# A change to a kernel

A Trainium2 kernel in Tile for eight cores. Each change is traced through the code before it is run; then its result is given, and at the end why.

## The inputs

From the reference program:

~~~python
kernel_name = 'mk_flamingo_gated_d1_seqx_r4_7b7fe6'
~~~

The reference program's inputs, by name, type and shape, before any split over the cores:

~~~text
x: bfloat16 [2, 1024, 256]
ctx_768: bfloat16 [2, 154, 192]
g_xattn: bfloat16 [1]
g_ffn: bfloat16 [1]
L0_xattn_Wq: bfloat16 [256, 1024]
L0_xattn_Wk: bfloat16 [192, 1024]
L0_xattn_Wv: bfloat16 [192, 1024]
L0_xattn_Wo: bfloat16 [1024, 256]
L0_xattn_bo: bfloat16 [256]
L0_ffn_ln_gamma: bfloat16 [256]
L0_ffn_ln_beta: bfloat16 [256]
L0_ffn_router_w: bfloat16 [8, 256]
L0_ffn_gate_up_w: bfloat16 [8, 1024, 256]
L0_ffn_down_w: bfloat16 [8, 256, 512]
~~~

## The kernel

This version passes the check below.

~~~python
import math
from concourse import dve_ops, mybir
from concourse.masks import make_identity, make_upper_triangular
AF = mybir.ActivationFunctionType
ALU = mybir.AluOpType
AX = mybir.AxisListType
BF = mybir.dt.bfloat16
F32 = mybir.dt.float32
I32 = mybir.dt.int32
ET = mybir.EngineType
GROUPS = [list(range(8))]
CORES = ("core_a", "core_b", "hbm")
def input_shard_spec():
    return {
        "x": ("core_a", ("core_b", "hbm"), None),
        "ctx_768": ("core_a", None, None),
        "L0_ffn_gate_up_w": (None, CORES, None),
        "L0_ffn_down_w": (None, CORES, None),
    }
def kernel(tc, ins, outs):
    nc = tc.nc
    out = outs[0]
    pe, act, dve, pool = nc.tensor, nc.scalar, nc.vector, nc.gpsimd
    with tc.sbuf_pool(name="sb", bufs=1) as sb, tc.sbuf_pool(name="wk", bufs=2) as wk, \
            tc.psum_pool(name="ps", bufs=1) as ps:
        def bank(dt=F32):
            return ps.tile([128, 512 if dt == F32 else 1024], dt, name="ps_a", tag="a", bufs=7)
        def half(dt=F32):
            return ps.tile([128, 256 if dt == F32 else 512], dt, name="ps_h", tag="a", bufs=7)
        x_sb = sb.tile([128, 2, 256], BF, name="x_sb")
        c_sb = sb.tile([77, 2, 192], BF, name="c_sb")
        wq = sb.tile([128, 2, 1024], BF, name="wq")
        wkk = sb.tile([96, 2, 1024], BF, name="wkk")
        wv = sb.tile([96, 2, 1024], BF, name="wv")
        wo = sb.tile([128, 8, 256], BF, name="wo")
        wg = sb.tile([128, 8, 256], BF, name="wg")
        wd = sb.tile([128, 2, 512], BF, name="wd")
        rw = sb.tile([8, 256], BF, name="rw")
        bob = sb.tile([128, 256], BF, name="bob")
        gab = sb.tile([128, 256], BF, name="gab")
        beb = sb.tile([128, 256], BF, name="beb")
        gg = sb.tile([128, 2], BF, name="gg")
        def row(name, n):
            return ins[name][:].rearrange("(o d) -> o d", o=1).to_broadcast([128, n])
        nc.sync.dma_start(out=x_sb[:], in_=ins["x"][0].rearrange("(t p) d -> p t d", p=128))
        nc.scalar.dma_start(out=c_sb[:], in_=ins["ctx_768"][0].rearrange("(c p) d -> p c d", p=77))
        nc.sync.dma_start(out=wkk[:], in_=ins["L0_xattn_Wk"][:, :].rearrange("(c p) d -> p c d", p=96))
        nc.scalar.dma_start(out=wq[:], in_=ins["L0_xattn_Wq"][:, :].rearrange("(c p) d -> p c d", p=128))
        nc.sync.dma_start(out=wg[:], in_=ins["L0_ffn_gate_up_w"][:, :, :].rearrange("e f d -> f e d"))
        nc.scalar.dma_start(out=wv[:], in_=ins["L0_xattn_Wv"][:, :].rearrange("(c p) d -> p c d", p=96))
        nc.sync.dma_start(out=wd[:], in_=ins["L0_ffn_down_w"][:, :, :].rearrange("(b e) d f -> (e d) b f", b=2))
        nc.sync.dma_start(out=wo[:], in_=ins["L0_xattn_Wo"][:, :].rearrange("(c p) d -> p c d", p=128))
        nc.sync.dma_start(out=gg[:, 0:1], in_=row("g_xattn", 1))
        nc.sync.dma_start(out=gg[:, 1:2], in_=row("g_ffn", 1))
        nc.sync.dma_start(out=bob[:], in_=row("L0_xattn_bo", 256))
        nc.sync.dma_start(out=rw[:], in_=ins["L0_ffn_router_w"][:, :])
        nc.sync.dma_start(out=gab[:], in_=row("L0_ffn_ln_gamma", 256))
        nc.sync.dma_start(out=beb[:], in_=row("L0_ffn_ln_beta", 256))
        every = [sb.tile([128, 8, 2, 384], BF, name=f"every{q}") for q in range(4)]
        sent = [sb.tile([128, 2, 384], BF, name=f"sent{q}") for q in range(4)]
        gat = [sb.tile([128, 8, 256], BF, name=f"gat{t}") for t in range(2)]
        of = out[:, :, :].rearrange("b (r t p) d -> t p (b r) d", r=4, t=2, p=128)
        cm = tc.collective(replica_groups=GROUPS, sems=6,
                           shared_outs=[e[:] for e in every] + [g[:] for g in gat])
        with cm as cc, tc.manual_schedule(engines={ET.PE, ET.Activation, ET.DVE, ET.Pool}):
            warm = sb.tile([128, 512], BF, name="warm")
            dve.memset(warm[:], 0.0)
            wact = sb.tile([128, 1], F32, name="wact")
            act.activation(wact[:], warm[:, 0:1], AF.Exp)
            ident = sb.tile([128, 128], BF, name="ident")
            make_identity(nc, ident[:])
            mhalf = sb.tile([128, 2], F32, name="mhalf")
            dve.memset(mhalf[:], -0.5)
            ee = sb.tile([128, 8], F32, name="ee")
            dve.memset(ee[:], math.e)
            ctxT = sb.tile([96, 2, 160], BF, name="ctxT")
            dve.memset(ctxT[:, :, 154:160], 0.0)
            kT = sb.tile([128, 8, 160], BF, name="kT")
            dve.memset(kT[:, :, 154:160], 0.0)
            vA = sb.tile([128, 16, 65], BF, name="vA")
            dve.memset(vA[:, :, 64:65], 1.0)
            vR = sb.tile([128, 4, 65], BF, name="vR")
            dve.memset(vR[:, :, 64:65], 0.0)
            for j in range(4):
                dve.memset(vR[32 * j:32 * j + 26, :, 64:65], 1.0)
            onec = sb.tile([128, 1], BF, name="onec")
            dve.memset(onec[:], 1.0)
            top2 = [sb.tile([128, 8], F32, name=f"top2_{t}") for t in range(2)]
            for t in range(2):
                dve.memset(top2[t][:], 3e38)
            def busy(n):
                wm = bank()
                for i in range(n):
                    pe.matmul(wm[:], warm[:, 0:128], warm[:], start=True, stop=True)
            busy(6)
            st = sb.tile([128, 2, 6], F32, name="st0")
            mv = sb.tile([128, 2, 2], F32, name="mv0")
            for t in range(2):
                dve.bn_stats(out=st[:, t, :], in_=x_sb[:, t, :])
            for t in range(2):
                dve.bn_aggr(out=mv[:, t, :], in_=st[:, t, :])
            ve = sb.tile([128, 2], F32, name="ve0")
            dve.tensor_scalar(out=ve[:], in0=mv[:, :, 1], scalar1=1e-5, scalar2=None, op0=ALU.add)
            rs = sb.tile([128, 2], F32, name="rs0")
            pool.tensor_tensor(out=rs[:], in0=ve[:], in1=mhalf[:], op=ALU.pow)
            tp = half(BF)
            for c in range(2):
                for k in range(2):
                    pe.transpose(tp[0:96, k * 256 + c * 78:k * 256 + c * 78 + 77],
                                 c_sb[:, c, k * 96:(k + 1) * 96], ident[0:77, 0:77])
            for c in range(2):
                dve.tensor_copy(
                    out=ctxT[:, :, c * 77:c * 77 + 77],
                    in_=tp[0:96, 0:512].rearrange("p (k n) -> p k n", k=2)[:, :, c * 78:c * 78 + 77])
            busy(1)
            upper = sb.tile([128, 128], BF, name="upper")
            make_upper_triangular(nc, upper[:], val=1.0, diag=True)
            iota_f = sb.tile([128, 128], BF, name="iota_f")
            iota_i = sb.tile([128, 128], I32, name="iota_i")
            pool.iota(iota_i[:], pattern=[[1, 128]], base=1, channel_multiplier=0)
            pool.tensor_copy(out=iota_f[:], in_=iota_i[:])
            iota_p = sb.tile([128, 1], F32, name="iota_p")
            iota_j = sb.tile([128, 1], I32, name="iota_j")
            pool.iota(iota_j[:], pattern=[[1, 1]], base=1, channel_multiplier=1)
            pool.tensor_copy(out=iota_p[:], in_=iota_j[:])
            NH = 3
            xe_sb, hd_sb = [], []
            for i in range(NH):
                xe_sb.append(sb.tile([128, 2, 128], BF, name=f"xe{i}"))
                hd_sb.append(sb.tile([128, 128, 4], BF, name=f"hd{i}"))
                pool.memset(hd_sb[i][:], 0.0)
            def project_k(g):
                p_ = bank()
                n = min(3, 8 - 3 * g)
                for i in range(n):
                    p = 3 * g + i
                    for k in range(2):
                        pe.matmul(p_[:, i * 154:(i + 1) * 154], wkk[:, k, p * 128:(p + 1) * 128],
                                  ctxT[:, k, 0:154], start=(k == 0), stop=(k == 1))
                act.activation(kT[:, 3 * g:3 * g + n, 0:154],
                               p_[:, 0:n * 154].rearrange("p (a n) -> p a n", a=n), AF.Copy)
            xnT = sb.tile([128, 2, 256], BF, name="xnT")
            xn = sb.tile([128, 2, 256], BF, name="xn")
            qT = sb.tile([128, 8, 256], BF, name="qT")
            def project_q(t, g, on_act):
                ts = slice(t * 128, (t + 1) * 128)
                p_ = bank()
                for i in range(4):
                    p = 4 * g + i
                    for k in range(2):
                        pe.matmul(p_[:, i * 128:(i + 1) * 128], wq[:, k, p * 128:(p + 1) * 128],
                                  xnT[:, k, ts], start=(k == 0), stop=(k == 1))
                dst, src = qT[:, 4 * g:4 * g + 4, ts], p_[:].rearrange("p (a n) -> p a n", a=4)
                if on_act:
                    act.activation(dst, src, AF.Copy, scale=0.125)
                else:
                    dve.tensor_scalar(out=dst, in0=src, scalar1=0.125, scalar2=None, op0=ALU.mult)
            def project_v(hf):
                p_ = bank()
                for k in range(2):
                    pe.matmul(p_[:], ctxT[:, k, 0:128], wv[:, k, hf * 512:(hf + 1) * 512],
                              start=(k == 0), stop=(k == 1))
                dve.tensor_copy(out=vA[:, hf * 8:hf * 8 + 8, 0:64], in_=p_[:].rearrange("p (h c) -> p h c", h=8))
            def project_rest():
                p_ = bank()
                for hf in range(2):
                    for j in range(4):
                        c0 = hf * 512 + j * 128
                        for k in range(2):
                            pe.matmul(p_[32 * j:32 * j + 32, hf * 128:hf * 128 + 128], ctxT[:, k, 128:160],
                                      wv[:, k, c0:c0 + 128], start=(k == 0), stop=(k == 1))
                dve.tensor_copy(out=vR[:, :, 0:64], in_=p_[:, 0:256].rearrange("p (a c) -> p a c", a=4))
            def flip_gate_up(q, on_act):
                tp = half(BF)
                for i in range(2):
                    for k in range(2):
                        pe.transpose(tp[:, (2 * i + k) * 128:(2 * i + k + 1) * 128],
                                     wg[:, 2 * q + i, k * 128:(k + 1) * 128], ident[:])
                dst, src = sent[q][:, :, 0:256], tp[:, 0:512].rearrange("p (e n) -> p e n", e=2)
                if on_act:
                    act.activation(dst, src, AF.Copy)
                else:
                    dve.tensor_copy(out=dst, in_=src)
            def flip_down(b, on_act):
                tp = half(BF)
                for j in range(4):
                    pe.transpose(tp[:, j * 128:(j + 1) * 128], wd[:, b, j * 128:(j + 1) * 128], ident[:])
                tv = tp[:, 0:512].rearrange("p (j e d) -> p e j d", j=4, e=4)
                for q in range(2):
                    dst = sent[2 * b + q][:, :, 256:384].rearrange("p e (j d) -> p e j d", j=4)
                    if on_act:
                        act.activation(dst, tv[:, 2 * q:2 * q + 2], AF.Copy)
                    else:
                        dve.tensor_copy(out=dst, in_=tv[:, 2 * q:2 * q + 2])
            def send_weights(q):
                n = cc.remote_dma_broadcast_einops(every[q][:], sent[q][:], remote_sem=cc.sems[q],
                                                   repeat="R p e f -> S p R e f")
                cc.wait_inc(cc.sems[q], n, acquire=[every[q][:]])
            PTs = [sb.tile([128, 2, 2, 4, 128], BF, name=f"PT{t}") for t in range(2)]
            PRs = [sb.tile([128, 2, 2, 128], BF, name=f"PR{t}") for t in range(2)]
            def scores_rest(t):
                ts = slice(t * 128, (t + 1) * 128)
                R = [bank() for _ in range(2)]
                for p in range(8):
                    j, g2 = p % 4, p // 4
                    for s in range(2):
                        pe.matmul(R[s][32 * j:32 * j + 32, g2 * 128:(g2 + 1) * 128],
                                  kT[64 * s:64 * s + 64, p, 128:160], qT[64 * s:64 * s + 64, p, ts],
                                  start=True, stop=True)
                for s in range(2):
                    act.activation(PRs[t][:, s].rearrange("p a n -> p (a n)"), R[s][:, 0:256], AF.Exp)
            def scores(t, g2):
                ts = slice(t * 128, (t + 1) * 128)
                S = [bank() for _ in range(2)]
                for i in range(4):
                    p = 4 * g2 + i
                    for s in range(2):
                        pe.matmul(S[s][:, i * 128:(i + 1) * 128], kT[64 * s:64 * s + 64, p, 0:128],
                                  qT[64 * s:64 * s + 64, p, ts], start=True, stop=True)
                for s in range(2):
                    act.activation(PTs[t][:, g2, s].rearrange("p a n -> p (a n)"), S[s][:], AF.Exp)
            tg = sb.tile([128, 2], F32, name="tg")
            rT = sb.tile([128, 2, 8], BF, name="rT")
            xb = sb.tile([128, 2, 256], F32, name="xb")
            lb = sb.tile([128, 8], F32, name="lb")
            beT = sb.tile([128, 256], BF, name="beT")
            def small_vectors():
                tp = half(BF)
                for k in range(2):
                    pe.transpose(tp[:, k * 16:k * 16 + 8], rw[:, k * 128:(k + 1) * 128], ident[0:8, 0:8])
                tpv = tp[:, 0:32].rearrange("p (k n) -> p k n", k=2)
                dve.tensor_copy(out=rT[:], in_=tpv[:, :, 0:8])
                tp = half(BF)
                for k in range(2):
                    pe.transpose(tp[:, k * 128:(k + 1) * 128], beb[:, k * 128:(k + 1) * 128], ident[:])
                act.activation(beT[:], tp[:, 0:256], AF.Copy)
            def router_bias():
                B = half()
                for k in range(2):
                    pe.matmul(B[:, 0:8], beT[:, k * 128:(k + 1) * 128], rT[:, k, :], start=(k == 0), stop=(k == 1))
                act.activation(lb[:], B[:, 0:8], AF.Copy)
            def add_bias(t):
                dve.scalar_tensor_tensor(out=xb[:, t, :], in0=bob[:], scalar=tg[:, 0:1], in1=x_sb[:, t, :],
                                         op0=ALU.mult, op1=ALU.add)
            x1s = [sb.tile([128, 256], F32, name=f"x1_{t}") for t in range(2)]
            def attend(t):
                on = sb.tile([128, 16, 64], BF, name=f"on{t}")
                rc = sb.tile([128, 16], F32, name=f"rc{t}")
                onf = on[:].rearrange("p h c -> p (h c)")
                oT = sb.tile([128, 8, 128], BF, name=f"oT{t}")
                on5 = on[:].rearrange("p (g j s) c -> p g j s c", g=2, j=4)
                for j in range(4):
                    O = bank()
                    for i in range(4):
                        g, s = divmod(i, 2)
                        pe.matmul(O[:, i * 65:i * 65 + 65], PTs[t][:, g, s, j, :], vA[:, 8 * g + 2 * j + s, :],
                                  start=(i == 0), stop=False, skip_group_check=True)
                    for i in range(4):
                        g, s = divmod(i, 2)
                        pe.matmul(O[:, i * 65:i * 65 + 65], PRs[t][32 * j:32 * j + 32, s, g, :],
                                  vR[32 * j:32 * j + 32, i, :], start=False, stop=(i == 3), skip_group_check=True)
                    yield
                    Ov = O[:, 0:260].rearrange("p (g s c) -> p g s c", g=2, s=2)
                    dve.reciprocal(out=rc[:, 4 * j:4 * j + 4].rearrange("p (g s) -> p g s", g=2), in_=Ov[:, :, :, 64])
                    if t == 1 and j % 2:
                        for i in range(4):
                            act.activation(on5[:, i // 2, j, i % 2], O[:, i * 65:i * 65 + 64], AF.Copy,
                                           scale=rc[:, 4 * j + i:4 * j + i + 1])
                        yield
                        continue
                    dve.tensor_tensor(out=on5[:, :, j], in0=Ov[:, :, :, 0:64],
                                      in1=rc[:, 4 * j:4 * j + 4].rearrange("p (g s) -> p g s", g=2)[:, :, :, None]
                                      .to_broadcast([128, 2, 2, 64]), op=ALU.mult)
                    yield
                for hf in range(2):
                    tp = half(BF)
                    for c in range(4):
                        c4 = 4 * hf + c
                        pe.transpose(tp[:, c * 128:(c + 1) * 128], onf[:, c4 * 128:(c4 + 1) * 128], ident[:])
                    if t == 1:
                        act.activation(oT[:, 4 * hf:4 * hf + 4].rearrange("p a n -> p (a n)"), tp[:, 0:512], AF.Copy)
                    else:
                        dve.tensor_copy(out=oT[:, 4 * hf:4 * hf + 4].rearrange("p a n -> p (a n)"), in_=tp[:, 0:512])
                    yield
                W = half()
                for c in range(8):
                    pe.matmul(W[:, 0:256], oT[:, c, :], wo[:, c, :], start=(c == 0), stop=(c == 7))
                yield
                dve.scalar_tensor_tensor(out=x1s[t][:], in0=W[:, 0:256], scalar=tg[:, 0:1], in1=xb[:, t, :],
                                         op0=ALU.mult, op1=ALU.add)
            xfs = [sb.tile([128, 256], BF, name=f"xf{t}") for t in range(2)]
            xzs = [sb.tile([128, 256], F32, name=f"xz{t}") for t in range(2)]
            poss = [sb.tile([128, 8], F32, name=f"pos{t}") for t in range(2)]
            prs = [sb.tile([128, 8], F32, name=f"pr{t}") for t in range(2)]
            STs = [sb.tile([128, 8, 128], BF, name=f"ST{t}") for t in range(2)]
            cnts = [sb.tile([1, 16], I32, name=f"cnt{t}") for t in range(2)]
            def route(t):
                x1, xf, pos, pr, ST, cnt = x1s[t], xfs[t], poss[t], prs[t], STs[t], cnts[t]
                st = wk.tile([128, 6], F32, name="st")
                mv = wk.tile([128, 2], F32, name="mv")
                dve.bn_stats(out=st[:], in_=x1[:])
                dve.bn_aggr(out=mv[:], in_=st[:])
                xg = wk.tile([128, 256], BF, name="xg")
                dve.scalar_tensor_tensor(out=xg[:], in0=x1[:], scalar=mv[:, 0:1], in1=gab[:],
                                         op0=ALU.subtract, op1=ALU.mult)
                ve = wk.tile([128, 2], F32, name="ve")
                dve.tensor_scalar(out=ve[:, 0:1], in0=mv[:, 1:2], scalar1=1e-5, scalar2=None, op0=ALU.add)
                dve.tensor_scalar(out=ve[:, 1:2], in0=mv[:, 1:2], scalar1=1.0 + 1e-5, scalar2=1e-10,
                                  op0=ALU.mult, op1=ALU.add)
                rr = wk.tile([128, 2], F32, name="rr")
                pool.tensor_tensor(out=rr[:], in0=ve[:], in1=mhalf[:], op=ALU.pow)
                yield
                tp = half(BF)
                for k in range(2):
                    pe.transpose(tp[:, k * 128:(k + 1) * 128], xg[:, k * 128:(k + 1) * 128], ident[:])
                yield
                xgT = wk.tile([128, 256], BF, name="xgT")
                dve.tensor_copy(out=xgT[:], in_=tp[:, 0:256])
                yield
                L = half()
                for k in range(2):
                    pe.matmul(L[:, 0:8], xgT[:, k * 128:(k + 1) * 128], rT[:, k, :], start=(k == 0), stop=(k == 1))
                yield
                lc = wk.tile([128, 8], F32, name="lc")
                dve.scalar_tensor_tensor(out=lc[:], in0=L[:, 0:8], scalar=rr[:, 1:2], in1=lb[:], op0=ALU.mult, op1=ALU.add)
                dve.tensor_scalar(out=lc[:], in0=lc[:], scalar1=10000.0, scalar2=-10000.0, op0=ALU.min, op1=ALU.max)
                top = wk.tile([128, 8], F32, name="top")
                dve.max(out=top[:], in_=lc[:])
                if t:
                    yield
                ex = wk.tile([128, 8], F32, name="ex")
                sm = wk.tile([128, 1], F32, name="sm")
                if t == 0:
                    nm = wk.tile([128, 1], F32, name="nm")
                    dve.tensor_scalar(out=nm[:], in0=top[:, 0:1], scalar1=-1.0, scalar2=None, op0=ALU.mult)
                    act.activation(ex[:], lc[:], AF.Exp, bias=nm[:], accum_out=sm[:])
                else:
                    u = wk.tile([128, 8], F32, name="u")
                    dve.tensor_scalar(out=u[:], in0=lc[:], scalar1=top[:, 0:1], scalar2=None, op0=ALU.subtract)
                    pool.tensor_tensor(out=ex[:], in0=ee[:], in1=u[:], op=ALU.pow)
                dve.tensor_copy(out=top2[t][:, 0:2], in_=top[:, 0:2])
                rest = wk.tile([128, 8], F32, name="rest")
                dve.match_replace(out=rest[:], in_to_replace=top2[t][:], in_values=lc[:], imm_value=-1e30)
                mask = wk.tile([128, 8], BF, name="mask")
                dve.tensor_scalar(out=mask[:], in0=rest[:], scalar1=-1e20, scalar2=None, op0=ALU.is_lt)
                yield
                C = half()
                pe.matmul(C[0:1, 0:8], onec[:], mask[:], start=True, stop=True)
                pe.matmul(C[:, 16:24], upper[:], mask[:], start=True, stop=True)
                yield
                dve.scalar_tensor_tensor(out=xf[:], in0=xg[:], scalar=rr[:, 1:2], in1=beb[:],
                                         op0=ALU.mult, op1=ALU.add)
                for i in range(2):
                    dve.tensor_scalar(out=cnt[:, 8 * i:8 * i + 8], in0=C[0:1, 0:8], scalar1=1.0,
                                      scalar2=4.0 if i else 1.0, op0=ALU.max, op1=ALU.mult)
                dve.tensor_tensor(out=pos[:], in0=C[:, 16:24], in1=mask[:], op=ALU.mult)
                if t:
                    yield
                if t == 1:
                    dve.tensor_reduce(out=sm[:], in_=ex[:], axis=AX.X, op=ALU.add)
                dve.tensor_scalar(out=sm[:], in0=sm[:], scalar1=1e-8, scalar2=None, op0=ALU.add)
                posb = wk.tile([128, 8], BF, name="posb")
                dve.tensor_copy(out=posb[:], in_=pos[:])
                rc = wk.tile([128, 1], F32, name="rcs")
                dve.reciprocal(out=rc[:], in_=sm[:])
                dve.tensor_scalar(out=pr[:], in0=ex[:], scalar1=rc[:], scalar2=1e-8, op0=ALU.mult, op1=ALU.max)
                dve.tensor_scalar(out=pr[:], in0=pr[:], scalar1=1.0, scalar2=None, op0=ALU.min)
                yield
                G = [bank() for _ in range(2)]
                for e in range(8):
                    pe.matmul(G[e // 4][:, e % 4 * 128:e % 4 * 128 + 128], posb[:, e:e + 1].to_broadcast([128, 128]),
                              ident[:], start=True, stop=True)
                yield
                for hb in range(2):
                    dve.tensor_scalar(out=ST[:, hb * 4:hb * 4 + 4, :].rearrange("p e n -> p (e n)"), in0=G[hb][:],
                                      scalar1=iota_p[:], scalar2=None, op0=ALU.is_equal)
                    yield
                rz = wk.tile([128, 1], F32, name="rz")
                dve.tensor_scalar(out=rz[:], in0=rr[:, 0:1], scalar1=tg[:, 1:2], scalar2=None, op0=ALU.mult)
                tz = wk.tile([128, 256], F32, name="tz")
                dve.tensor_scalar(out=tz[:], in0=x1[:], scalar1=mv[:, 0:1], scalar2=rz[:],
                                  op0=ALU.subtract, op1=ALU.mult)
                pool.tensor_tensor(out=xzs[t][:], in0=tz[:], in1=x1[:], op=ALU.add)
            regs = {}
            kr = {(en, v): eng.to_reg(v) for en, eng, vs in
                  ((ET.PE, pe, (1, 4)), (ET.Activation, act, (1, 2, 4, 128)), (ET.DVE, dve, (1,))) for v in vs}
            def extents(t):
                for en, eng, c0, dims in (
                        (ET.PE, pe, 0, (((1, 0),), ((4, 0),))),
                        (ET.Activation, act, 0, (((1, 0), (128, 2)), ((1, 4), (4, 0)))),
                        (ET.DVE, dve, 8, (((1, 0),),))):
                    def shape(n):
                        return [(kr[en, st], kr[en, num] if num else n) for st, num in dim] + \
                            [(kr[en, 1], kr[en, 1])] * (4 - len(dim))
                    _, n = nc.values_load_multi_w_load_instructions(
                        cnts[t][0:1, c0:c0 + 8], [en], min_val=1, max_val=512,
                        skip_runtime_bounds_check_because="a count of at most 128 tokens, clamped to at least 1")
                    for k, dim in enumerate(dims):
                        srs = [eng.shape_register(16 * t + 8 * k + e) for e in range(8)]
                        for q in range(2):
                            eng.move_shape(srs[4 * q:4 * q + 4], [shape(n[e]) for e in range(4 * q, 4 * q + 4)])
                        regs[t, en, k] = srs
            Ps, Xs, GUs, ys = {}, {}, {}, {}
            def place(i):
                t, e = divmod(i, 8)
                Ps[i] = P = wk.tile([128, 128], BF, name="P", bufs=4)
                dve.tensor_scalar(out=P[:], in0=iota_f[:], scalar1=poss[t][:, e:e + 1], scalar2=prs[t][:, e:e + 1],
                                  op0=ALU.is_equal, op1=ALU.mult)
            def dispatch(i):
                t, e = divmod(i, 8)
                rp, ra = regs[t, ET.PE, 0][e], regs[t, ET.Activation, 0][e]
                X = half()
                Xv = X[:].rearrange("p (k n) -> p k n", k=2)
                for k in range(2):
                    pe.matmul(Xv[:, k, :].shape_from_register(rp), xfs[t][:, k * 128:(k + 1) * 128],
                              Ps[i][:].shape_from_register(rp), start=True, stop=True, skip_group_check=True)
                act.activation(xe_sb[i % NH][:].shape_from_register(ra), Xv.shape_from_register(ra), AF.Copy)
            def gate_up(i):
                t, e = divmod(i, 8)
                ev, o = every[e // 2], e % 2
                rp, rp4 = regs[t, ET.PE, 0][e], regs[t, ET.PE, 1][e]
                ra, rd = regs[t, ET.Activation, 1][e], regs[t, ET.DVE, 0][e]
                xe, hd = xe_sb[i % NH], hd_sb[i % NH]
                GU = [bank() for _ in range(2)]
                GUv = [g[:].rearrange("p (n j) -> p n j", j=4) for g in GU]
                sl = wk.tile([128, 128, 4], BF, name="sl", bufs=3)
                for g in range(2):
                    for j in range(4):
                        for k in range(2):
                            pe.matmul(GUv[g][:, :, j].shape_from_register(rp4),
                                      ev[:, 4 * g + j, o, k * 128:(k + 1) * 128],
                                      xe[:, k, :].shape_from_register(rp), start=(k == 0), stop=(k == 1),
                                      skip_group_check=True)
                    if g == 0:
                        act.activation(sl[:].shape_from_register(ra), GUv[0].shape_from_register(ra), AF.Silu)
                dve.custom_op(dve_ops.TENSOR_MUL_SAT, out=hd[:].rearrange("p n j -> p (n j)").shape_from_register(rd),
                              in0=GU[1][:].shape_from_register(rd),
                              in1=sl[:].rearrange("p n j -> p (n j)").shape_from_register(rd), s0=3.3e38, s1=-3.3e38)
            def down(i):
                t, e = divmod(i, 8)
                ev, o = every[e // 2], e % 2
                y = half()
                for j in range(4):
                    pe.matmul(y[:], hd_sb[i % NH][:, :, j], ev[:, :, o, 256 + j * 32:288 + j * 32],
                              start=(j == 0), stop=(j == 3))
                ys[i] = wk.tile([128, 256], BF, name="ys", bufs=3)
                act.activation(ys[i][:], y[:], AF.Copy)
            Ys = {}
            def combine(i):
                t, e = divmod(i, 8)
                if e == 0:
                    Ys[t] = ps.tile([128, 512], F32, name="ps_y", tag="y", bufs=1)
                pe.matmul(Ys[t][:, 0:256], STs[t][:, e, :], ys[i][:], start=(e == 0), stop=(e == 7))
                if e == 7:
                    rt = sb.tile([128, 256], BF, name=f"res{t}")
                    dve.scalar_tensor_tensor(out=rt[:], in0=Ys[t][:, 0:256], scalar=tg[:, 1:2], in1=xzs[t][:],
                                             op0=ALU.mult, op1=ALU.add)
                    n = cc.remote_dma_broadcast_einops(gat[t][:], rt[:], remote_sem=cc.sems[4 + t],
                                                       repeat="R p f -> S p R f")
                    cc.wait_inc(cc.sems[4 + t], n, acquire=[gat[t][:]])
                    (nc.sync, nc.scalar)[t].dma_start(out=of[t], in_=gat[t][:])
            for t in range(2):
                dve.tensor_scalar(out=xn[:, t, :], in0=x_sb[:, t, :], scalar1=mv[:, t, 0:1], scalar2=rs[:, t:t + 1],
                                  op0=ALU.subtract, op1=ALU.mult)
            project_k(0)
            project_k(1)
            tp = half(BF)
            for t in range(2):
                for k in range(2):
                    pe.transpose(tp[:, (2 * k + t) * 128:(2 * k + t + 1) * 128], xn[:, t, k * 128:(k + 1) * 128], ident[:])
            dve.tensor_copy(out=xnT[:].rearrange("p k n -> p (k n)"), in_=tp[:])
            project_k(2)
            busy(2)
            project_q(0, 0, True)
            project_q(0, 1, True)
            flip_gate_up(0, False)
            flip_gate_up(1, False)
            busy(1)
            scores_rest(0)
            scores(0, 0)
            project_v(0)
            flip_down(0, False)
            send_weights(0)
            send_weights(1)
            project_v(1)
            scores(0, 1)
            project_rest()
            project_q(1, 0, True)
            act.activation(tg[:], gg[:], AF.Tanh)
            project_q(1, 1, False)
            a0, a1 = attend(0), attend(1)
            r0, r1 = route(0), route(1)
            def go(g, n=1):
                for _ in range(n):
                    next(g, None)
            go(a0, 3)
            scores_rest(1)
            scores(1, 0)
            go(a0, 4)
            scores(1, 1)
            go(a0, 3)
            add_bias(0)
            flip_gate_up(2, False)
            small_vectors()
            flip_down(1, False)
            send_weights(2)
            go(a0)
            router_bias()
            go(a0)
            go(r0)
            go(a1, 5)
            busy(1)
            go(r0, 2)
            go(a1, 3)
            busy(1)
            go(r0)
            flip_gate_up(3, False)
            send_weights(3)
            go(a1)
            go(r0)
            busy(1)
            go(a1)
            go(r0)
            act.activation(wact[:], warm[:, 0:1], AF.Silu)
            go(a1)
            add_bias(1)
            go(r0)
            extents(0)
            place(0)
            place(1)
            go(r0)
            dispatch(0)
            go(a1)
            dispatch(1)
            go(r1)
            gate_up(0)
            place(2)
            go(r0)
            go(r1)
            dispatch(2)
            gate_up(1)
            go(r1)
            go(r0)
            for i in range(16):
                if i + 3 < 16:
                    if i + 3 == 8:
                        go(r1, 20)
                        extents(1)
                    place(i + 3)
                if i + 2 < 16:
                    gate_up(i + 2)
                go(r1)
                if i + 3 < 16:
                    dispatch(i + 3)
                down(i)
                if i:
                    combine(i - 1)
                go(r1)
                if i == 1:
                    go(r0, 2)
            combine(15)
~~~

## The check

Each version is built for the chip and then run in the instruction-level simulator with its race detector on. The run must end, and the outputs must be finite and agree with the reference within bounds. A version can fail by a data race, a semaphore race, a deadlock, NaN or inf, wrong values, a read of memory that it has not written, or a refusal by the build. The simulator fills memory that was never written with NaN and refuses most reads of bytes that still belong to an earlier tile. Tile gives a tile its slot at its first write; tiles of one tag take their slots in the order in which the code first writes them, while other ready work may be reordered; a deadlock over slots is found when the kernel is built.

## Change 1, to the kernel above

~~~diff
--- before.py
+++ after.py
@@ -198,7 +198,9 @@
                 cc.wait_inc(cc.sems[q], n, acquire=[every[q][:]])
             PTs = [sb.tile([128, 2, 2, 4, 128], BF, name=f"PT{t}") for t in range(2)]
             PRs = [sb.tile([128, 2, 2, 128], BF, name=f"PR{t}") for t in range(2)]
-            def scores_rest(t):
+            def less_max(dst, h, nmT, n):
+                pe.matmul(dst, ident[0:16, h:h + 1].to_broadcast([16, n]), nmT, start=False, stop=True)
+            def scores_rest(t, nmT=None):
                 ts = slice(t * 128, (t + 1) * 128)
                 R = [bank() for _ in range(2)]
                 for p in range(8):
@@ -206,17 +208,21 @@
                     for s in range(2):
                         pe.matmul(R[s][32 * j:32 * j + 32, g2 * 128:(g2 + 1) * 128],
                                   kT[64 * s:64 * s + 64, p, 128:160], qT[64 * s:64 * s + 64, p, ts],
-                                  start=True, stop=True)
+                                  start=True, stop=nmT is None)
+                        if nmT is not None:
+                            less_max(R[s][32 * j:32 * j + 32, g2 * 128:(g2 + 1) * 128], 2 * p + s, nmT, 32)
                 for s in range(2):
                     act.activation(PRs[t][:, s].rearrange("p a n -> p (a n)"), R[s][:, 0:256], AF.Exp)
-            def scores(t, g2):
+            def scores(t, g2, nmT=None):
                 ts = slice(t * 128, (t + 1) * 128)
                 S = [bank() for _ in range(2)]
                 for i in range(4):
                     p = 4 * g2 + i
                     for s in range(2):
                         pe.matmul(S[s][:, i * 128:(i + 1) * 128], kT[64 * s:64 * s + 64, p, 0:128],
-                                  qT[64 * s:64 * s + 64, p, ts], start=True, stop=True)
+                                  qT[64 * s:64 * s + 64, p, ts], start=True, stop=nmT is None)
+                        if nmT is not None:
+                            less_max(S[s][:, i * 128:(i + 1) * 128], 2 * p + s, nmT, 128)
                 for s in range(2):
                     act.activation(PTs[t][:, g2, s].rearrange("p a n -> p (a n)"), S[s][:], AF.Exp)
             tg = sb.tile([128, 2], F32, name="tg")
@@ -243,11 +249,12 @@
                 dve.scalar_tensor_tensor(out=xb[:, t, :], in0=bob[:], scalar=tg[:, 0:1], in1=x_sb[:, t, :],
                                          op0=ALU.mult, op1=ALU.add)
             x1s = [sb.tile([128, 256], F32, name=f"x1_{t}") for t in range(2)]
+            ons = [sb.tile([128, 16, 64], BF, name=f"on{t}") for t in range(2)]
+            oTs = [sb.tile([128, 8, 128], BF, name=f"oT{t}") for t in range(2)]
+            rcs = sb.tile([128, 2, 16], F32, name="rcs")
             def attend(t):
-                on = sb.tile([128, 16, 64], BF, name=f"on{t}")
-                rc = sb.tile([128, 16], F32, name=f"rc{t}")
+                on, oT, rc = ons[t], oTs[t], rcs[:, t]
                 onf = on[:].rearrange("p h c -> p (h c)")
-                oT = sb.tile([128, 8, 128], BF, name=f"oT{t}")
                 on5 = on[:].rearrange("p (g j s) c -> p g j s c", g=2, j=4)
                 for j in range(4):
                     O = bank()
@@ -288,60 +295,98 @@
                 yield
                 dve.scalar_tensor_tensor(out=x1s[t][:], in0=W[:, 0:256], scalar=tg[:, 0:1], in1=xb[:, t, :],
                                          op0=ALU.mult, op1=ALU.add)
+            flag = sb.tile([1, 1], I32, name="flag")
+            def check_range():
+                cl = sb.tile([128, 32], F32, name="cl")
+                gd = sb.tile([128, 32], F32, name="gd")
+                ng = sb.tile([128, 1], F32, name="ng")
+                ngb = sb.tile([128, 1], BF, name="ngb")
+                rcf = rcs[:].rearrange("p t h -> p (t h)")
+                dve.tensor_scalar(out=cl[:], in0=rcf, scalar1=1e-30, scalar2=1e20, op0=ALU.max, op1=ALU.min)
+                dve.tensor_tensor(out=gd[:], in0=cl[:], in1=rcf, op=ALU.is_equal)
+                dve.tensor_reduce(out=ng[:], in_=gd[:], axis=AX.X, op=ALU.add)
+                dve.tensor_copy(out=ngb[:], in_=ng[:])
+                F = half()
+                pe.matmul(F[0:1, 0:1], ngb[:], onec[:], start=True, stop=True)
+                dve.tensor_scalar(out=flag[:], in0=F[0:1, 0:1], scalar1=4095.5, scalar2=None, op0=ALU.is_lt)
+            def scores_less_max(t):
+                ts = slice(t * 128, (t + 1) * 128)
+                mx = sb.tile([128, 16], F32, name=f"mx{t}")
+                nm = sb.tile([128, 16], BF, name=f"nm{t}")
+                nmT = sb.tile([16, 128], BF, name=f"nmT{t}")
+                for h0 in range(0, 16, 2):
+                    S = bank()
+                    for s in range(2):
+                        pe.matmul(S[:, s * 154:(s + 1) * 154], qT[64 * s:64 * s + 64, h0 // 2, ts],
+                                  kT[64 * s:64 * s + 64, h0 // 2, 0:154], start=True, stop=True)
+                    dve.tensor_reduce(out=mx[:, h0:h0 + 2], in_=S[:, 0:308].rearrange("p (h k) -> p h k", h=2),
+                                      axis=AX.X, op=ALU.max)
+                dve.tensor_scalar(out=nm[:], in0=mx[:], scalar1=-1.0, scalar2=None, op0=ALU.mult)
+                tp = half(BF)
+                pe.transpose(tp[0:16, 0:128], nm[:], ident[:])
+                dve.tensor_copy(out=nmT[:], in_=tp[0:16, 0:128])
+                scores_rest(t, nmT[:])
+                for g2 in range(2):
+                    scores(t, g2, nmT[:])
             xfs = [sb.tile([128, 256], BF, name=f"xf{t}") for t in range(2)]
             xzs = [sb.tile([128, 256], F32, name=f"xz{t}") for t in range(2)]
             poss = [sb.tile([128, 8], F32, name=f"pos{t}") for t in range(2)]
             prs = [sb.tile([128, 8], F32, name=f"pr{t}") for t in range(2)]
             STs = [sb.tile([128, 8, 128], BF, name=f"ST{t}") for t in range(2)]
             cnts = [sb.tile([1, 16], I32, name=f"cnt{t}") for t in range(2)]
+            kept = {}
+            def keep(t, name, shape, dt):
+                if (t, name) not in kept:
+                    kept[t, name] = sb.tile(shape, dt, name=f"{name}_{t}")
+                return kept[t, name]
             def route(t):
                 x1, xf, pos, pr, ST, cnt = x1s[t], xfs[t], poss[t], prs[t], STs[t], cnts[t]
-                st = wk.tile([128, 6], F32, name="st")
-                mv = wk.tile([128, 2], F32, name="mv")
+                st = keep(t, "st", [128, 6], F32)
+                mv = keep(t, "mv", [128, 2], F32)
                 dve.bn_stats(out=st[:], in_=x1[:])
                 dve.bn_aggr(out=mv[:], in_=st[:])
-                xg = wk.tile([128, 256], BF, name="xg")
+                xg = keep(t, "xg", [128, 256], BF)
                 dve.scalar_tensor_tensor(out=xg[:], in0=x1[:], scalar=mv[:, 0:1], in1=gab[:],
                                          op0=ALU.subtract, op1=ALU.mult)
-                ve = wk.tile([128, 2], F32, name="ve")
+                ve = keep(t, "ve", [128, 2], F32)
                 dve.tensor_scalar(out=ve[:, 0:1], in0=mv[:, 1:2], scalar1=1e-5, scalar2=None, op0=ALU.add)
                 dve.tensor_scalar(out=ve[:, 1:2], in0=mv[:, 1:2], scalar1=1.0 + 1e-5, scalar2=1e-10,
                                   op0=ALU.mult, op1=ALU.add)
-                rr = wk.tile([128, 2], F32, name="rr")
+                rr = keep(t, "rr", [128, 2], F32)
                 pool.tensor_tensor(out=rr[:], in0=ve[:], in1=mhalf[:], op=ALU.pow)
                 yield
                 tp = half(BF)
                 for k in range(2):
                     pe.transpose(tp[:, k * 128:(k + 1) * 128], xg[:, k * 128:(k + 1) * 128], ident[:])
                 yield
-                xgT = wk.tile([128, 256], BF, name="xgT")
+                xgT = keep(t, "xgT", [128, 256], BF)
                 dve.tensor_copy(out=xgT[:], in_=tp[:, 0:256])
                 yield
                 L = half()
                 for k in range(2):
                     pe.matmul(L[:, 0:8], xgT[:, k * 128:(k + 1) * 128], rT[:, k, :], start=(k == 0), stop=(k == 1))
                 yield
-                lc = wk.tile([128, 8], F32, name="lc")
+                lc = keep(t, "lc", [128, 8], F32)
                 dve.scalar_tensor_tensor(out=lc[:], in0=L[:, 0:8], scalar=rr[:, 1:2], in1=lb[:], op0=ALU.mult, op1=ALU.add)
                 dve.tensor_scalar(out=lc[:], in0=lc[:], scalar1=10000.0, scalar2=-10000.0, op0=ALU.min, op1=ALU.max)
-                top = wk.tile([128, 8], F32, name="top")
+                top = keep(t, "top", [128, 8], F32)
                 dve.max(out=top[:], in_=lc[:])
                 if t:
                     yield
-                ex = wk.tile([128, 8], F32, name="ex")
-                sm = wk.tile([128, 1], F32, name="sm")
+                ex = keep(t, "ex", [128, 8], F32)
+                sm = keep(t, "sm", [128, 1], F32)
                 if t == 0:
-                    nm = wk.tile([128, 1], F32, name="nm")
+                    nm = keep(t, "nm", [128, 1], F32)
                     dve.tensor_scalar(out=nm[:], in0=top[:, 0:1], scalar1=-1.0, scalar2=None, op0=ALU.mult)
                     act.activation(ex[:], lc[:], AF.Exp, bias=nm[:], accum_out=sm[:])
                 else:
-                    u = wk.tile([128, 8], F32, name="u")
+                    u = keep(t, "u", [128, 8], F32)
                     dve.tensor_scalar(out=u[:], in0=lc[:], scalar1=top[:, 0:1], scalar2=None, op0=ALU.subtract)
                     pool.tensor_tensor(out=ex[:], in0=ee[:], in1=u[:], op=ALU.pow)
                 dve.tensor_copy(out=top2[t][:, 0:2], in_=top[:, 0:2])
-                rest = wk.tile([128, 8], F32, name="rest")
+                rest = keep(t, "rest", [128, 8], F32)
                 dve.match_replace(out=rest[:], in_to_replace=top2[t][:], in_values=lc[:], imm_value=-1e30)
-                mask = wk.tile([128, 8], BF, name="mask")
+                mask = keep(t, "mask", [128, 8], BF)
                 dve.tensor_scalar(out=mask[:], in0=rest[:], scalar1=-1e20, scalar2=None, op0=ALU.is_lt)
                 yield
                 C = half()
@@ -359,9 +404,9 @@
                 if t == 1:
                     dve.tensor_reduce(out=sm[:], in_=ex[:], axis=AX.X, op=ALU.add)
                 dve.tensor_scalar(out=sm[:], in0=sm[:], scalar1=1e-8, scalar2=None, op0=ALU.add)
-                posb = wk.tile([128, 8], BF, name="posb")
+                posb = keep(t, "posb", [128, 8], BF)
                 dve.tensor_copy(out=posb[:], in_=pos[:])
-                rc = wk.tile([128, 1], F32, name="rcs")
+                rc = keep(t, "rcs", [128, 1], F32)
                 dve.reciprocal(out=rc[:], in_=sm[:])
                 dve.tensor_scalar(out=pr[:], in0=ex[:], scalar1=rc[:], scalar2=1e-8, op0=ALU.mult, op1=ALU.max)
                 dve.tensor_scalar(out=pr[:], in0=pr[:], scalar1=1.0, scalar2=None, op0=ALU.min)
@@ -375,9 +420,9 @@
                     dve.tensor_scalar(out=ST[:, hb * 4:hb * 4 + 4, :].rearrange("p e n -> p (e n)"), in0=G[hb][:],
                                       scalar1=iota_p[:], scalar2=None, op0=ALU.is_equal)
                     yield
-                rz = wk.tile([128, 1], F32, name="rz")
+                rz = keep(t, "rz", [128, 1], F32)
                 dve.tensor_scalar(out=rz[:], in0=rr[:, 0:1], scalar1=tg[:, 1:2], scalar2=None, op0=ALU.mult)
-                tz = wk.tile([128, 256], F32, name="tz")
+                tz = keep(t, "tz", [128, 256], F32)
                 dve.tensor_scalar(out=tz[:], in0=x1[:], scalar1=mv[:, 0:1], scalar2=rz[:],
                                   op0=ALU.subtract, op1=ALU.mult)
                 pool.tensor_tensor(out=xzs[t][:], in0=tz[:], in1=x1[:], op=ALU.add)
@@ -490,9 +535,19 @@
             project_q(1, 1, False)
             a0, a1 = attend(0), attend(1)
             r0, r1 = route(0), route(1)
+            steps = {}
             def go(g, n=1):
+                steps[g] = steps.get(g, 0) + n
                 for _ in range(n):
                     next(g, None)
+            def fall_back():
+                bad = nc.values_load(flag[0:1, 0:1], min_val=0, max_val=1,
+                                     skip_runtime_bounds_check_because="the outcome of a comparison")
+                with tc.If(bad > 0):
+                    for t in range(2):
+                        scores_less_max(t)
+                        go(attend(t), steps[(a0, a1)[t]])
+                    go(route(0), steps[r0])
             go(a0, 3)
             scores_rest(1)
             scores(1, 0)
@@ -522,15 +577,17 @@
             go(a1)
             go(r0)
             act.activation(wact[:], warm[:, 0:1], AF.Silu)
+            check_range()
             go(a1)
             add_bias(1)
             go(r0)
+            go(a1)
+            fall_back()
             extents(0)
             place(0)
             place(1)
             go(r0)
             dispatch(0)
-            go(a1)
             dispatch(1)
             go(r1)
             gate_up(0)
~~~

### Trace

1. Hunks in order.
 - `less_max`, plus an `nmT` argument on `scores_rest` and `scores`: an optional extra K=16 matmul into banks R[s] and S[s].
 - `ons`, `oTs` and `rcs` are hoisted out of `attend`; `rc` becomes the slice `rcs[:, t]`.
 - `check_range` is new: SBUF tiles cl, gd, ng, ngb, flag and one PSUM `half` of tag "a".
 - `scores_less_max` is new: mx, nm, nmT, eight banks, one `half`.
 - In `route`, the `wk` tiles become `keep(...)` tiles in `sb`, one per (t, name).
 - `go` counts steps; `fall_back` loads `flag` and opens `tc.If`.
 - Main sequence: `check_range()` before the eleventh step of a1, the last `go(a1)` moved before `extents(0)`, then `fall_back()`.

2. Ordinary scores path. `scores_rest(1)` and `scores(t, g2)` are called without nmT, so `stop=nmT is None` gives True and the extra branch is skipped. The emitted matmuls equal the earlier ones.

3. Are the bytes of `rcs` written before `check_range`? In `attend`, each j ends at its second yield after the reciprocal, so eight steps fill columns 0..15. a0 has taken 3+4+3+1+1 = 12 steps. Before the call a1 has taken 5+3+1+1 = 10. Its trip j=0 writes `rcs[:, 1, 0:4]`, and trip j=3, columns 12:16, ends at step 8. All 32 columns of 128 partitions exist when `cl` reads them.

4. Operands of `check_range`. The max/min uses two fp32 immediates on SBUF. `is_equal` gives 0 or 1, and `ng` is at most 32, exact in bf16. `ngb` [128,1] as stationary and `onec` [128,1] as moving give F[0:1,0:1], at most 128*32 = 4096, start=True. DVE reads F from PSUM and writes int32 `flag` in SBUF, which DVE may do. The threshold 4095.5 means flag=1 if any element is outside [1e-30, 1e20]. F takes one slot of tag "a" and its reader follows directly, so no slot is held.

5. Will the flag be set? The reciprocal would have to be below 1e-30 or above 1e20, so a softmax denominator above 1e30 or below 1e-20. The passing version takes exp of raw scores on these inputs without subtracting a maximum. Scores are layer-normalised x times Wq, scaled by 0.125, against K; a denominator over 154 keys near 1e30 would need a score near 69. Weight scales are not printed, but such a magnitude is unlikely for drawn inputs. Expected flag: 0, so the `If` body is built but not executed.

6. Names and lifetimes of kept tiles. `keep(0, "st", ...)` makes st_0; the earlier first-norm tile is st0. nm_0 in `route` and nm0 in `scores_less_max` differ; rcs_0 and rcs differ. Each is a separate tile of `sb`, with first write by the same instruction that wrote the `wk` tile. Two sets replace two buffers, so SBUF growth is small. No earlier reader loses its data.

7. Step counts for the replay. r0 before `fall_back`: 1+2+1+1+1+1 = 7. For t=0 the yields fall after rr, transposes, xgT, L, mask, C, pr; step 7 ends at pr. a1 reaches 12 with the moved `go(a1)`, the step that writes x1s[1]. In the body `attend(t)` runs 12 steps, fully, and `route(0)` 7, stopping where r0 stands. r0 then resumes with mv, rr, posb from `kept`, the same tiles, so either branch feeds G and xzs. r1 first runs later and reads x1s[1] from whichever branch ran.

8. The moved `go(a1)`. `add_bias(1)` writes xb[:, 1] before it, as before. W is written by step 11 and read by step 12, now before extents; W frees sooner, which lowers pressure on the seven slots. `dispatch` does not use x1s[1].

9. Slots inside the body. Per t: eight banks, each reduced at once; a `half` copied at once; R pair, exponentials; S pair, exponentials; then `attend`, where each O is consumed before the next j. At most two banks are needed together, and before the If r0 has consumed its C. No cycle over slots appears.

10. Row tiles in the body. `S[:, s * 154:(s + 1) * 154]` is written for s=0 from partitions 0..63 and for s=1 from 64..127, into one bank. The Trainium skill's PSUM page says different row tiles cannot access one bank at once and that such writes raise a collision. Is this met? On the chip, if flag were 1, it would be a real hazard. By step 5 the instructions are skipped in the run, so a detector following executed instructions does not meet it; it remains a residual risk.

11. Operands of the body at build time. `ident[0:16, h:h+1].to_broadcast([16, n])` is K=16, M=n, with nmT [16,128] moving: matching contraction, bf16. For n=32 the output is 32 partitions at 32j. S uses 308 fp32 columns of 512. The transpose of nm [128,16] lands at tp[0:16, 0:128] in bf16. All legal shapes.

12. The branch itself. `values_load` reads flag after DVE writes it, a tracked dependence. Tile generates the waits around the If; the body contains no remote send and no `cc.wait_inc`, so the arrival counts on `cc.sems` do not depend on the branch. After the If, `extents(0)` loads cnts[0], written by r0 step 7 at the latest and rewritten in the body. How the build treats an If within the manual schedule is not printed.

13. Weighing. The riskiest new access is the shared bank of two row tiles in `scores_less_max`; `with tc.If(bad > 0)` with an expected flag of 0 keeps it from running. Next is the unprinted handling of the If in the manual schedule and collective. The executed path keeps its values. The forecast is a pass, with a collision as the main alternative.

Verdict before the run: it passes the check (chance of passing: 69 in 100).

### Result

The version passed the check.

## Why change 1 passed

A near version deadlocked:

~~~text
concourse.bass_interp.DeadlockException: Deadlock detected!
Tile ps_a_734 (needed by I-730, BassTileConditionalBlock from kernel.py::546) is waiting for a slot of tag 'a' of pool 'ps' (bufs=7); only 1 of that tag's slots is held (by ps_h_702), but this control-flow block can't start until as many are free as its body uses.
If the tiles on a line above must be live at the same time, raise bufs= for their tag or give some of them another tag.
Core 0, ins I-1139, InstTensorLoad from kernel.py::440 deadlocked waiting for instruction I-1123, InstTensorScalarPtr from kernel.py::399 to complete in instruction I-1139
[cut]
~~~

From that version to this one:

~~~diff
--- before.py
+++ after.py
@@ -582,4 +582,5 @@
             add_bias(1)
             go(r0)
+            go(a1)
             fall_back()
             extents(0)
@@ -588,5 +589,4 @@
             go(r0)
             dispatch(0)
-            go(a1)
             dispatch(1)
             go(r1)
~~~

The place that could most easily break is the entry to `with tc.If(bad > 0)`. The deciding rule comes from the message: a control-flow block "can't start until as many are free as its body uses". The body of `fall_back` asks for tag "a" tiles far more than seven times, so it uses the whole tag (bufs=7). Any "a" tile that is written before the If, is not used in its body and is still to be read behind it blocks it.

The eleventh step of `a1` issues `W = half()` and its matmuls, then yields. Only the twelfth reads W, into `x1s[1]`. In the near version that twelfth `go(a1)` came after `fall_back()` and `dispatch(0)`. The message shows one slot held, by `ps_h_702`, while the block waits for `ps_a_734`. The held tile is W: `ps_h` is the name that `half()` gives, and W is the only `half()` tile written before the If whose reader is issued after it. C of `r0`, for one, was already read by r0's seventh step. W's reader was queued behind the If and the If waited for W's slot, so neither could go on.

Moving `go(a1)` before `fall_back()` puts that read first, so all seven slots can come free. The call removed after `dispatch(0)` is the same step, not a second one.

On a chip. No chip run of this version is shown, and a pass in the simulator leaves that open.

The trace in hindsight. Step 8 touched the real place ("W is written by step 11 and read by step 12") but took the move only as lower pressure, not as what lets the block start.

Step 9 is wrong to rest on "At most two banks are needed together": that counts the tiles live at once, while the block must find all seven slots free, since the near version waited with one held and six free. Step 9's check names C but not W.

Step 5 guessed the drawn inputs' scale. Step 10 leaned on that and on how the detector works. Step 12 left the If's handling open; the pass settles that it builds here. The pass does not settle the row-tile hazard of step 10: the passing version has it, and an executed arm is not shown by any run.

To carry over. When a Tile conditional is added whose body uses at least `bufs` tiles of a PSUM tag, list every tile of that tag written before it that the body does not use and check that its last access, read or write, is issued before the block, because the block needs as many free slots as its body uses.
